# A change to a kernel

A Trainium2 kernel in raw Bass. Each change is traced through the code before it is run; then its result is given, and at the end why.

## The inputs

The reference program's inputs, by name, type and shape:

~~~text
x: float32 [8, 112, 1024]
ctx_4096: float32 [8, 375, 1024]
L0_attn_W_in: float32 [4096, 1024]
L0_attn_conv_w: float32 [2048, 4]
L0_attn_conv_b: float32 [2048]
L0_attn_W_x: float32 [96, 2048]
L0_attn_W_dt: float32 [2048, 64]
L0_attn_b_dt: float32 [2048]
L0_attn_A_log: float32 [2048, 16]
L0_attn_D: float32 [2048]
L0_attn_W_out: float32 [1024, 2048]
L0_ffn_router_weight: float32 [64, 1024]
L0_ffn_router_bias: float32 [64]
L0_ffn_expert_bias: float32 [64, 1024]
~~~

## The kernel

This version passes the check below. Parts that the changes do not touch are left out, as marked.

~~~python
import concourse.bass as bass
from concourse import mybir
from contextlib import ExitStack
F32 = mybir.dt.float32
F32R = mybir.dt.float32r
ALU = mybir.AluOpType
ACT = mybir.ActivationFunctionType
AX = mybir.AxisListType
B, L, H = 8, 112, 1024
DI, NS, R, KC = 2048, 16, 64, 4
SK = 375
E = 64
P = 128
G, GB = 2, 4
GT = GB * L
NI, NK = DI // P, H // P
NQ, QI = 4, 4
QD = QI * P
SSM = R + 2 * NS
SC = SK // 3
LN_EPS, RMS_EPS = 1e-5, 1e-6
LAG = 2
STEPS = NS * GB
EARLY = 4
LATE = 2
LOG_EXP = "natural_log_exp_and_others"
def quad_plan(it):
    g, dq = it // NQ, it % NQ
    y = [("y", (it - 1) // NQ, (it - 1) % NQ, i) for i in range(QI)] if it else []
    dt = [("dt", (it + 1) // NQ, (it + 1) % NQ, i) for i in range(QI)] if it < G * NQ - 1 else []
    gates = [("gate", g, QI * dq + i) for i in range(QI)]
    if it == NQ - 1:
        return [(y[i], 3 + i, 3 + i) for i in range(QI)] + [
            (("ssm", 1), 12, 23), (("ssm_tokens", 1), 25, 25), (gates[0], 28, 33), (("ssm_back", 1), 36, 36)] + [
            (dt[i], 38 + i, 38 + i) for i in range(QI)] + [
            (gates[1], 42, 48), (gates[2], 50, 56), (gates[3], 58, 63)]
    if it == NQ:
        return [(y[i], 3 + i, 3 + i) for i in range(QI)] + [
            (gates[0], 8, 14), (gates[1], 16, 22), (dt[0], 23, 23), (dt[1], 24, 24), (gates[2], 26, 32),
            (dt[2], 33, 33), (dt[3], 34, 34), (gates[3], 36, 42), (("out", 1, 0), 44, 50), (("out", 1, 1), 52, 58)]
    first = EARLY + QI * it if g == 0 else 2 + QI * (it - NQ - 1)
    jobs = [("out" if g else "x", g, first + i) for i in range(QI)] + gates
    small = {1: y[:2], 2: y[2:], 3: dt[:2], 4: dt[2:]}
    plan = []
    for p, job in enumerate(jobs):
        two = small.get(p, [])
        plan += [(what, 8 * p + i, 8 * p + i) for i, what in enumerate(two)]
        plan += [(job, 8 * p + (2 if two else 1), 8 * p + 7)]
    return plan
PLAN = [quad_plan(it) for it in range(G * NQ)]
ACC_ORDER = ([("x", 0, i) for i in range(EARLY)] + [what for plan in PLAN for what, _, _ in plan] +
             [("out", 1, NI - LATE + i) for i in range(LATE)])
RING = []
for _what in [("ssm", 0)] + ACC_ORDER:
    if _what[0] == "ssm":
        RING += [("W_x", _what[1], 0), ("W_x", _what[1], 1)]
    elif _what[0] in ("x", "gate", "out"):
        RING += [_what]
WEIGHT_USE = {_what: _n for _n, _what in enumerate(RING)}
MISC = {_what: _n for _n, _what in enumerate(
    [("ssm", 0), ("ssm_tokens", 0), ("ssm_back", 0)] + [("dt", 0, 0, i) for i in range(QI)] +
    [what for what in ACC_ORDER if what[0] not in ("x", "gate", "out")] +
    [("y", G - 1, NQ - 1, i) for i in range(QI)])}
def matmul_steps(first, last, count):
    return [last - (count - 1 - k) * (last - first + 1) // count for k in range(count)]
FROM_PE = {}
for _it, _plan in enumerate(PLAN):
    for _what, _, _last in _plan:
        FROM_PE.setdefault(_it * STEPS + _last + 2, []).append(_what)
def job_bank(what):
    kind, i = what[0], what[-1]
    return (i + 1) % 2 if kind in ("y", "dt") else {"ssm": 0, "ssm_tokens": 1, "ssm_back": 0}[kind]
def y_pairs(it):
    return (2, 3, 4, 5) if it in (NQ - 1, NQ) else (6, 7, 10, 11)
def y_steps(it):
    return (14, 16, 18, 20) if it in (NQ - 1, NQ) else (17, 20, 24, 28)
def soft_pairs(it):
    return (26, 27, 28, 29) if it == NQ - 1 else (24, 25, 27, 28)
def u_steps(it):
    return (54, 57, 60, 62) if it == NQ - 1 else (51, 54, 58, 61)
def soft_at(it):
    return 10 if it == NQ - 1 else 9
def tail_uses():
    order = []
    for g in range(G):
        for what, parts in (("out", 2), ("xT1", 2), ("scores", 1), ("eT", 1), ("pv", 2), ("xT2", 2), ("logits", 1),
                            ("wT", 1), ("mix", 2)):
            order += [(what, b, k) for b in range(GB * g, GB * (g + 1)) for k in range(parts)]
    return order
TAIL = tail_uses()
TAIL_AT = {what: n for n, what in enumerate(TAIL)}
def decoder_layer(nc, x, ctx, ctx_t, w_in, w_out, w_x, w_dt, conv_w, conv_b, b_dt, a_log, d_skip,
                  w_router, b_router, e_bias, out):
    bc_rows = nc.dram_tensor("bc_rows", (G, 2 * NS, GT), F32, kind="Internal").ap()
    with ExitStack() as stack:
        def sb(name, shape, dtype=F32):
            return stack.enter_context(nc.sbuf_tensor(name, shape, dtype))
        def bank(name):
            return stack.enter_context(nc.psum_tensor(name, [P, 512], F32))
        def sem(name):
            return stack.enter_context(nc.semaphore(name))
        xs = sb("xs", [P, G, NI, GT])
        xnT = sb("xnT", [P, NK, B * L])
        c_region = sb("c_region", [P, NS * GT])
# ... lines 105 to 129 left out
        w_first = arena[:, 0:4 * NK * P].rearrange("p (s n) -> p s n", s=4)
        dt = arena[:, 0:2 * QI * GT].rearrange("p (s i t) -> p s i t", s=2, i=QI)
        decay = arena[:, 2 * QI * GT:].rearrange("p (s b i t) -> p s b i t", s=2, b=GB, i=QI)
        u = u_region[:, :].rearrange("p (s i t) -> p s i t", s=2, i=QI)
# ... lines 134 to 142 left out
        kv = arena[0:SC, 0:2 * 3 * H].rearrange("p (s c n) -> p s c n", s=2, c=3)
        xs_free = xs[:, 0, :, :].rearrange("p i t -> p (i t)")
        xt = [xs_free[0:L, s * H:(s + 1) * H] for s in range(GB)]
        xn = [xs_free[0:L, (GB + s) * H:(GB + s + 1) * H] for s in range(GB - 1)] + [tmp[0:L, 0:H]]
# ... lines 147 to 154 left out
        Y = [bank(f"y{b}") for b in range(GB)]
        BB = bank("b")
        DB = [bank(f"drive{k}") for k in range(2)]
        ACC = bank("acc")
        TB = Y + [ACC, DB[1]]
        OB = [BB, DB[0]]
# ... lines 161 to 196 left out
        dt_ready = sem("dt_ready")
        u_ready = sem("u_ready")
# ... lines 199 to 236 left out
        TAIL_READ = {"out": (x1_added, 2), "xT1": (q1_ready, 2), "scores": (e_ready, 1), "eT": (eT_ready, 1),
                     "pv": (x2_added, 2), "xT2": (q2_ready, 2), "logits": (er_ready, 1), "wT": (wT_ready, 1),
                     "mix": (mixed, 2)}
        def read_of(what):
            kind, g, i = what[0], what[1], what[-1]
            it = NQ * g + what[2] if len(what) == 4 else 0
            return {"x": (raw_copied, i + 1), "gate": (gate_raw, NI * g + i + 1), "out": (o_copied, i + 1),
                    "y": (y_copied, QI * it + i + 1) if it < G * NQ - 1 else (y_skip, QI * it + i + 1),
                    "dt": (lin_done, QI * it + i + 1), "ssm": (ssm_rows, 2 * g + 1),
                    "ssm_tokens": (ssm_chain, 7 * g + 1), "ssm_back": (ssm_rows, 2 * g + 2)}[kind]
        def source(n):
            kind, g, i = RING[n]
            return {"x": w_in[i, :, :], "gate": w_in[(NI + i) % (2 * NI), :, :], "out": w_out[i, :, :],
                    "W_x": w_x[i % 2, :, :]}[kind]
        block = stack.enter_context(nc.Block())
        @block.sync
        def _(sp):
            def load_x(b):
                sp.dma_start(xt0[b % 4], x[b, :, :]).then_inc(x_in[b % 4], 16)
            def load_first(i):
                sp.dma_start(w_first[:, i % 4, :], w_in[i, :, :]).then_inc(wf_in[i % 4], 16)
            def load_weights(n, weights):
                if n >= 2:
                    sp.wait_ge(w_used, n - 1)
                sp.dma_start(wr[:, n % 2, 0:weights.shape[1]], weights).then_inc(w_in_sem[n % 2], 16)
            def load_wdt(it):
                if it >= 2:
                    sp.wait_ge(misc_full, MISC[("dt", (it - 2) // NQ, (it - 2) % NQ, QI - 1)] + 1)
                dq = it % NQ
                sp.dma_start(wdt[:, it % 2, :], w_dt[:, dq * QD:(dq + 1) * QD]).then_inc(wdt_in[it % 2], 16)
            def load_b(state):
                if state >= 2:
                    sp.wait_ge(b_full, state - 1)
                sp.dma_start(b_ring[:, state % 2, :],
                             bc_rows[state // (NQ * NS), state % NS, :].partition_broadcast(P))\
                  .then_inc(b_in[state % 2], 16)
# ... lines 273 to 290 left out
            def store_bc(g):
                sp.wait_ge(ssm_rows, 2 * g + 2)
                sp.dma_start(bc_rows[g, :, :], ssm_t[R:SSM, :]).then_inc(bc_stored, 16)
                sp.wait_ge(bc_stored, 16 * (g + 1))
            def load_c(g, k):
                if g:
                    sp.wait_ge(hc_done, (NQ - 1) * STEPS + 4 * (k + 1) * GB)
                part = bc_rows[g, NS + 4 * k:NS + 4 * k + 4, :].rearrange("n t -> (n t)")
                sp.dma_start(c_region[:, 4 * k * GT:4 * (k + 1) * GT], part.partition_broadcast(P)).then_inc(c_in[k], 16)
# ... lines 300 to 308 left out
            for it in range(G * NQ):
                for n in range(NS):
                    if n == 0 and 1 <= it < G * NQ - 1:
                        load_wdt(it + 1)
                    if it == NQ - 1 and n == 10:
                        store_bc(1)
                    if it * NS + n + 2 < G * NQ * NS:
                        load_b(it * NS + n + 2)
                    if it == NQ - 1 and n in (11, 12, 13):
                        load_c(1, n - 11)
                    if it == NQ and n == 0:
                        load_c(1, 3)
                    for step in range(it * STEPS + n * GB, it * STEPS + (n + 1) * GB):
# ... lines 322 to 329 left out
            def load_kT(b):
                if b >= 2:
                    sp.wait_ge(tail_full, TAIL_AT[("scores", b - 2, 0)] + 1)
                sp.dma_start(kT[:, b % 2, :, :], ctx_t[b, :, :, :]).then_inc(t_kT[b % 2], 16)
            def load_kv(b):
                if b >= 2:
                    sp.wait_ge(tail_full, TAIL_AT[("pv", b - 2, 1)] + 1)
                sp.dma_start(kv[:, b % 2, :, :], ctx[b, :, :].rearrange("(c p) n -> p c n", p=SC))\
                  .then_inc(t_kv[b % 2], 16)
            def load_rows(b):
                sp.dma_start(xt[b % GB], x[b, :, :]).then_inc(t_x[b % GB], 16)
# ... lines 341 to 374 left out
                sp.wait_ge(t_out[s], 32)
        @block.gpsimd
        def _(pool):
            pool.memset(ident[:, :], 0.0).then_inc(ident_ok, 1)
            pool.memset(ones[:, :], 1.0)
            pool.memset(eps_ln[:, :], LN_EPS).then_inc(ident_ok, 1)
            pool.wait_ge(ident_ok, 2)
            pool.affine_select(out=ident[:, :], in_=ident[:, :], compare_op=ALU.not_equal, fill=1.0, base=0,
                               pattern=[[-1, P]], channel_multiplier=1).then_inc(ident_ok, 1)
            pool.wait_ge(xf_full, NI)
            pool.memset(decay[:, :, :, :, 0:1].rearrange("p s b i t -> p (s b i) t"), 0.0).then_inc(zero_cols, 1)
            def dt_times_x(it, i):
                g, dq = it // NQ, it % NQ
                pool.wait_ge(dt_ready, QI * it + i + 1)
                if it >= 2:
                    pool.wait_ge(drive_done, (it - 1) * STEPS)
                pool.tensor_tensor(u[:, it % 2, i, :], dt[:, it % 2, i, :], xs[:, g, QI * dq + i, :],
                                   ALU.mult).then_inc(u_ready, 1)
            def y_gate(it, i):
                g, dq = it // NQ, it % NQ
                pool.wait_ge(y_skip, QI * it + i + 1)
                pool.wait_ge(gate_silu, it + 1)
                col = xs[:, g, QI * dq + i, :]
                pool.tensor_tensor(col, col, gate[:, i, :], ALU.mult).then_inc(y_ready, 1)
            for i in range(QI):
                dt_times_x(0, i)
            for it in range(G * NQ):
                g, dq = it // NQ, it % NQ
                for n in range(NS):
                    if dq == 0 and n % 4 == 0:
                        pool.wait_ge(c_in[n // 4], 16 * (g + 1))
                    for b in range(GB):
                        q = n * GB + b
                        if it and q in y_steps(it):
                            y_gate(it - 1, y_steps(it).index(q))
                        if it < G * NQ - 1 and q in u_steps(it):
                            dt_times_x(it + 1, u_steps(it).index(q))
                        pool.wait_ge(scan_done, it * STEPS + q + 1)
                        c_n = c_bc[:, n, b * L:(b + 1) * L].unsqueeze(1).to_broadcast([P, QI, L])
                        pool.tensor_tensor(h[:, b, :, :], h[:, b, :, :], c_n, ALU.mult).then_inc(hc_done, 1)
            for i in range(QI):
                y_gate(G * NQ - 1, i)
        @block.scalar
        def _(act):
            def norm_scale(s, count, mv, lv, rs):
                act.wait_ge(mv, count)
                act.activation(stats[:, s, 14:15], stats[:, s, 13:14], ACT.Ln, bias=eps_ln[0:L, :]).then_inc(lv, 1)
                act.wait_ge(lv, count)
                act.activation(stats[:, s, 15:16], stats[:, s, 14:15], ACT.Exp, scale=-0.5).then_inc(rs, 1)
            def conv_start(psum, i, g):
                act.activation(xs[:, g, i, :], psum[:, 0:GT], ACT.Identity,
                               bias=cb[:, i:i + 1], scale=cw[:, i, KC - 1:KC]).then_inc(conv_started, 1)
            def norm_columns(b):
                for half in range(2):
                    act.wait_ge(lnT_full, 2 * b + half + 1)
                    act.copy(xnT[:, 4 * half:4 * half + 4, b * L:(b + 1) * L],
                             Y[2 + half][:, 0:4 * L].rearrange("p (k t) -> p k t", k=4)).then_inc(lnT_used, 1)
# ... lines 432 to 440 left out
            for i in range(NI):
# ... lines 442 to 447 left out
                else:
                    done = range(GB) if i == GB else range(i - 1, i)
                    act.wait_ge(conv_chain, 3 * i)
                    part = xs[:, 0, done[0]:i, :]
                    act.activation(part, part, ACT.Silu).then_inc(x_silu, len(done))
            act.wait_ge(conv_chain, 3 * NI)
            part = xs[:, 0, NI - 1, :]
            act.activation(part, part, ACT.Silu).then_inc(x_silu, 1)
            act.preload_act_table_set(LOG_EXP)
            def ssm_copy(g, back=False):
                what = ("ssm_back" if back else "ssm", g)
                act.wait_ge(misc_full, MISC[what] + 1)
                act.copy(ssm_t[:, :], (ACC if g else DB[job_bank(what)])[0:SSM, 0:GT]).then_inc(ssm_rows, 1)
            def ssm_square(g):
                act.wait_ge(ssm_chain, 7 * g + 1)
                act.activation(tok_sq, tok, ACT.Square).then_inc(sq_ready, 1)
            def ssm_scale(g):
                act.wait_ge(ms_ready, g + 1)
                act.activation(ms[:, :, :], ms[:, :, :], ACT.Ln).then_inc(ms_log, 1)
                act.wait_ge(ms_log, g + 1)
                act.activation(ms[:, :, :], ms[:, :, :], ACT.Exp, scale=-0.5).then_inc(rs_ready, 1)
            def soft_start(it, i):
                g, dq = it // NQ, it % NQ
                what = ("dt", g, dq, i)
                act.wait_ge(misc_full, MISC[what] + 1)
                act.activation(lin[:, i, :], (ACC if it else DB[job_bank(what)])[:, 0:GT], ACT.Identity,
                               bias=bdt[:, QI * dq + i:QI * dq + i + 1]).then_inc(lin_done, 1)
            def soft_abs(it, i=slice(None), count=QI):
                act.wait_ge(lin_done, QI * (it + 1))
                if it >= 2:
                    act.wait_ge(u_ready, QI * (it - 1))
                act.activation(dt[:, it % 2, i, :], lin[:, i, :], ACT.Abs).then_inc(abs_done, count)
            def soft_exp_abs(it, i=slice(None), first=0, count=QI):
                d = dt[:, it % 2, i, :]
                act.wait_ge(abs_done, QI * it + first + count)
                act.activation(d, d, ACT.Exp, scale=-1.0).then_inc(soft_exp, count)
            def soft_log(it, i=slice(None), first=0, count=QI):
                d = dt[:, it % 2, i, :]
                act.wait_ge(soft_exp, QI * it + first + count)
                act.activation(d, d, ACT.Ln, bias=1.0).then_inc(soft_done, count)
            def decay_tile(it, n, i):
                state = it * NS + n
                act.wait_ge(dt_ready, QI * it + i + 1)
                if i == 0:
                    if state >= 2:
                        act.wait_ge(scan_done, GB * (state - 1))
                tile = QI * (it % NQ) + i
                a = act.activation(decay[:, state % 2, :, i, 1:L],
                                   dt[:, it % 2, i, :].rearrange("p (b t) -> p b t", b=GB)[:, :, 1:L],
                                   ACT.Exp, scale=a_neg[:, tile, n:n + 1])
                if i == QI - 1:
                    a.then_inc(decay_ready, 1)
            def b_copy(state):
                act.wait_ge(b_in[state % 2], 16 * (state // 2 + 1))
                if state:
                    act.wait_ge(drive_done, GB * state)
                act.copy(BB[:, 0:GT], b_ring[:, state % 2, :]).then_inc(b_full, 1)
            def x_silus(first, last):
                act.wait_ge(conv_chain, 3 * (NI + last))
                part = xs[:, 1, first:last, :]
                act.activation(part, part, ACT.Silu).then_inc(x_silu, last - first)
            def silus(it):
                act.wait_ge(gate_raw, QI * (it + 1))
                act.activation(gate[:, :, :], gate[:, :, :], ACT.Silu).then_inc(gate_silu, 1)
                if it < NQ - 1:
                    x_silus(EARLY + QI * it if it else 0, EARLY + QI * (it + 1))
                act.preload_act_table_set(LOG_EXP)
            def y_rows(it):
                act.wait_ge(dt_ready, QI * (it + 1))
                for b in range(GB):
                    act.wait_ge(yT_done, (it + 1) * STEPS - GB + b + 1)
                    act.copy(y_t[:, b, :], Y[b][0:L, :]).then_inc(y_out, 1)
# ... lines 520 to 538 left out
            def y_copy(it, i):
                g = it // NQ
                act.wait_ge(misc_full, MISC[("y", g, it % NQ, i)] + 1)
                if i >= 2:
                    act.wait_ge(y_skip, QI * it + i - 1)
                elif it:
                    act.wait_ge(y_skip, QI * it)
                act.copy(y_side[:, i % 2, :], ACC[:, 0:GT]).then_inc(y_copied, 1)
            def small_copy(what):
                kind, g, dq, i = what
                (y_copy if kind == "y" else soft_start)(NQ * g + dq, i)
            def from_pe(step):
                for what in FROM_PE.get(step, []):
                    if what[0] == "y":
                        y_copy(NQ * what[1] + what[2], what[3])
                    elif what[0] == "dt":
                        soft_start(NQ * what[1] + what[2], what[3])
                    elif what[0] in ("ssm", "ssm_back"):
                        ssm_copy(1, what[0] == "ssm_back")
                    elif what[0] != "ssm_tokens":
                        projected(what)
# ... lines 560 to 580 left out
            for it in range(G * NQ):
                for n in range(NS):
                    step = it * STEPS + n * GB
                    more = n < NS - 1 or it < last
                    from_pe(step)
                    if it in (NQ - 1, NQ) and n == 2:
                        silus(it - 1)
                    for i in range(QI):
                        if more:
                            decay_tile(it + (n + 1) // NS, (n + 1) % NS, i)
                        if i == 1:
                            from_pe(step + 1)
                    if it == 0 and n == 0:
                        projected(("x", 0, EARLY - 1))
                    from_pe(step + 2)
                    if more:
                        b_copy(it * NS + n + 1)
                    from_pe(step + 3)
                    if it == NQ - 1 and n == 7:
                        ssm_square(1)
                        ssm_scale(1)
                    if it < last and n == soft_at(it):
                        soft_abs(it + 1)
                    if it < last and n == soft_at(it) + 1:
                        soft_exp_abs(it + 1)
                    if it < last and n == soft_at(it) + 2:
                        soft_log(it + 1)
                    if n == 0 and it:
                        y_rows(it - 1)
                    if it and it not in (NQ - 1, NQ) and n == 2:
                        silus(it - 1)
            for step in range(G * NQ * STEPS, G * NQ * STEPS + 2):
                from_pe(step)
            y_rows(last)
            silus(last)
            for i in range(LATE):
                projected(("out", 1, NI - LATE + i))
            def out_columns(ho):
                act.wait_ge(w_used, len(RING) + 2 * (ho + 1))
                act.copy(xnT[:, ho, GT:2 * GT], OB[ho % 2][:, 0:GT]).then_inc(o_cols, 1)
            def columns(what, b, ready):
                for half in range(2):
                    n = TAIL_AT[(what, b, half)]
                    act.wait_ge(tail_full, n + 1)
                    act.copy(q_b[b % GB][:, 4 * half:4 * half + 4, :],
                             TB[n % 6][:, 0:4 * L].rearrange("p (k t) -> p k t", k=4)).then_inc(ready, 1)
            for g in range(G):
                batches = range(GB * g, GB * (g + 1))
                fill = (lambda k: out_columns(k)) if g == 0 else (lambda k: None)
                fill(0)
                for b in batches:
                    norm_scale(b % GB, b + 1, mv1, lv1, rs1)
                for b in batches:
                    columns("xT1", b, q1_ready)
                fill(1)
                for b in batches:
                    n = TAIL_AT[("scores", b, 0)]
                    act.wait_ge(max_ready, b + 1)
                    act.activation(e_b[b % GB], TB[n % 6][0:L, 0:SK], ACT.Exp, bias=sm[:, b % GB, 0:1],
                                   accum_out=sm[:, b % GB, 1:2]).then_inc(e_ready, 1)
                fill(2)
                for b in batches:
                    n = TAIL_AT[("eT", b, 0)]
                    act.wait_ge(tail_full, n + 1)
                    act.copy(eT[b % GB], TB[n % 6][0:SC, 0:3 * L].rearrange("p (c t) -> p c t", c=3))\
                       .then_inc(eT_ready, 1)
                fill(3)
                fill(4)
                for b in batches:
                    norm_scale(b % GB, b + 1, mv2, lv2, rs2)
                for b in batches:
                    columns("xT2", b, q2_ready)
                fill(5)
                for b in batches:
                    n = TAIL_AT[("logits", b, 0)]
                    act.wait_ge(rmax_ready, b + 1)
                    act.activation(e_r[b % GB], TB[n % 6][0:L, 0:E], ACT.Exp, bias=sm[:, b % GB, 3:4],
                                   accum_out=sm[:, b % GB, 4:5]).then_inc(er_ready, 1)
                fill(6)
                for b in batches:
                    n = TAIL_AT[("wT", b, 0)]
                    act.wait_ge(tail_full, n + 1)
                    act.copy(rT[b % GB], TB[n % 6][0:E, 0:L]).then_inc(wT_ready, 1)
                fill(7)
        @block.tensor
        def _(pe):
            def transpose(o, i, last=True, start=True):
                k = i.shape[0]
                return pe.matmul(o, lhsT=i, rhs=ident[0:k, 0:k], start=start, stop=last, is_transpose=True)
            def norm_turn(b):
                pe.wait_ge(xn_ready, b + 1)
                if b:
                    pe.wait_ge(lnT_used, 2 * b)
                for half in range(2):
                    for k in range(4):
                        last = transpose(Y[2 + half][:, k * L:(k + 1) * L],
                                         xn0[b % 3][:, (4 * half + k) * P:(4 * half + k + 1) * P])
                    last.then_inc(lnT_full, 1)
# ... lines 679 to 681 left out
            def small(what):
                if what in ACC_ORDER:
                    pe.wait_ge(*read_of(ACC_ORDER[ACC_ORDER.index(what) - 1]))
                    return ACC
                m = MISC[what]
                if what[0] == "y" and what[-1] < 2:
                    pe.wait_ge(scan_done, G * NQ * STEPS)
                elif m >= 2:
                    pe.wait_ge(*read_of(list(MISC)[m - 2]))
                return DB[job_bank(what)]
            def ssm_product(g, i):
                bank_ = small(("ssm", g)) if i == 0 else ACC if g else DB[job_bank(("ssm", g))]
# ... lines 694 to 697 left out
                last = pe.matmul(bank_[0:SSM, 0:GT], lhsT=wr[:, n % 2, (i % 8) * SSM:(i % 8 + 1) * SSM],
                                 rhs=xs[:, g, i, :], start=(i == 0), stop=(i == NI - 1))
                if i == 7:
                    last.then_inc(w_used, 1)
# ... lines 702 to 705 left out
            def ssm_tokens(g):
                bank_ = small(("ssm_tokens", g))
                pe.wait_ge(ssm_rows, 2 * g + 1)
                for b in range(GB):
                    last = transpose(bank_[0:L, b * SSM:(b + 1) * SSM], ssm_t[:, b * L:(b + 1) * L])
                last.then_inc(misc_full, 1)
            def ssm_back(g):
                bank_ = small(("ssm_back", g))
                pe.wait_ge(nrm_ready, g + 1)
                for b in range(GB):
                    last = transpose(bank_[0:SSM, b * L:(b + 1) * L], nrm[:, g, b, :])
                last.then_inc(misc_full, 1)
            def dt_tile(it, i):
                bank_ = small(("dt", it // NQ, it % NQ, i))
                pe.wait_ge(wdt_in[it % 2], 16 * (it // 2 + 1))
                pe.matmul(bank_[:, 0:GT], lhsT=wdt[:, it % 2, i * P:(i + 1) * P], rhs=ssm_t[0:R, :],
                          start=True, stop=True).then_inc(misc_full, 1)
            def y_tile(it, i):
                bank_ = small(("y", it // NQ, it % NQ, i))
                pe.wait_ge(y_out, GB * (it + 1))
                for b in range(GB):
                    last = transpose(bank_[:, b * L:(b + 1) * L], y_t[:, b, i * P:(i + 1) * P])
                last.then_inc(misc_full, 1)
            def sum_states(step):
                it, n, b = step // STEPS, step % STEPS // GB, step % GB
                pe.wait_ge(hc_done, step + 1)
                if n == 0 and it:
                    pe.wait_ge(y_out, GB * (it - 1) + b + 1)
                for i in range(QI):
                    last = transpose(Y[b][0:L, i * P:(i + 1) * P], h[:, b, i, :],
                                     last=(n == NS - 1 and i == QI - 1), start=(n == 0 and i == 0))
                last.then_inc(yT_done, 1)
            def projection(what, k):
                kind, g, i = what
                n = WEIGHT_USE[what]
                if k == 0:
                    pe.wait_ge(w_in_sem[n % 2], 16 * (n // 2 + 1))
                    if ACC_ORDER.index(what):
                        pe.wait_ge(*read_of(ACC_ORDER[ACC_ORDER.index(what) - 1]))
                if kind == "out":
                    rhs = xs[:, 0, 8 * (i % 2) + k, :]
                else:
                    half = 1 if kind == "x" else g
                    rhs = xnT[:, k, half * GT:(half + 1) * GT]
                last = pe.matmul(ACC[:, 0:GT], lhsT=wr[:, n % 2, k * P:(k + 1) * P], rhs=rhs,
                                 start=(k == 0), stop=(k == NK - 1))
                if k == NK - 1:
                    last.then_inc(w_used, 1)
            def early(j, ks):
                for k in ks:
                    projection(("x", 0, j), k)
# ... lines 757 to 759 left out
                    pe.wait_ge(lnT_used, 2 * GB)
                if i >= 2:
                    pe.wait_ge(conv_chain, 3 * (i - 1))
                for k in range(NK):
                    last = pe.matmul(Y[i % 2][:, 0:GT], lhsT=w_first[:, i % 4, k * P:(k + 1) * P],
                                     rhs=xnT[:, k, 0:GT], start=(k == 0), stop=(k == NK - 1))
                last.then_inc(xf_full, 1)
                if i < GB:
                    norm_turn(GB + i)
                if i >= GB + 1:
                    for t in (range(3) if i == GB + 1 else range(i - 3, i - 2) if i < NI - 1 else range(i - 3, i - 1)):
                        ssm_product(0, t)
            pe.wait_ge(lnT_used, 2 * B)
            early(0, range(0, 3))
            ssm_product(0, NI - 2)
            ssm_product(0, NI - 1)
            early(0, range(3, 5))
            ssm_tokens(0)
            early(0, range(5, 8))
            ssm_back(0)
            early(1, range(2))
            pe.wait_ge(ssm_rows, 2)
            for i in range(QI):
                dt_tile(0, i)
                early(1, range(2 + i, 3 + i))
            early(1, range(2 + QI, 8))
            early(2, range(8))
            early(3, range(8))
            for it in range(G * NQ):
                for q in range(STEPS):
                    step = it * STEPS + q
                    if step >= LAG:
                        sum_states(step - LAG)
                    for what, first, last in PLAN[it]:
                        kind = what[0]
                        if kind in ("x", "out", "gate"):
                            for k, at in enumerate(matmul_steps(first, last, NK)):
                                if at == q:
                                    projection(what, k)
                        elif kind == "ssm":
                            for i, at in enumerate(matmul_steps(first, last, NI)):
                                if at == q:
                                    ssm_product(1, i)
                        elif first == q and kind == "ssm_tokens":
                            ssm_tokens(1)
                        elif first == q and kind == "ssm_back":
                            ssm_back(1)
                        elif first == q:
                            (y_tile if kind == "y" else dt_tile)(NQ * what[1] + what[2], what[3])
            for step in range(G * NQ * STEPS - LAG, G * NQ * STEPS):
                sum_states(step)
            for i in range(LATE):
                for k in range(NK):
                    projection(("out", 1, NI - LATE + i), k)
            for i in range(QI):
                y_tile(NQ * G - 1, i)
            def output_tile(ho):
                if ho >= 2:
                    pe.wait_ge(o_cols, ho - 1)
                for hf in range(2):
                    n = len(RING) + 2 * ho + hf
                    pe.wait_ge(w_in_sem[n % 2], 16 * (n // 2 + 1))
                    for k in range(8):
                        last = pe.matmul(OB[ho % 2][:, 0:GT], lhsT=wr[:, n % 2, k * P:(k + 1) * P],
                                         rhs=xs[:, 1, 8 * hf + k, :], start=(hf == 0 and k == 0),
                                         stop=(hf == 1 and k == 7))
                    last.then_inc(w_used, 1)
            def tail_bank(what, b, part=0):
                n = TAIL_AT[(what, b, part)]
                if n >= 6:
                    w, bb, k = TAIL[n - 6]
                    read, parts = TAIL_READ[w]
                    pe.wait_ge(read, parts * bb + k + 1)
                return TB[n % 6]
            def turn_rows(what, b, ready):
                pe.wait_ge(ready, b + 1)
                for half in range(2):
                    bank_ = tail_bank(what, b, half)
                    for k in range(4):
                        last = transpose(bank_[:, k * L:(k + 1) * L],
                                         xn[b % GB][:, (4 * half + k) * P:(4 * half + k + 1) * P])
                    last.then_inc(tail_full, 1)
            pe.wait_ge(y_ready, 2 * NQ * QI)
            for g in range(G):
                batches = range(GB * g, GB * (g + 1))
                fill = (lambda k: output_tile(k)) if g == 0 else (lambda k: None)
                pe.wait_ge(*((o_cols, NK) if g else (o_added, NK)))
                for b in batches:
                    for half in range(2):
# ... lines 849 to 851 left out
                        last.then_inc(tail_full, 1)
                fill(0)
                for b in batches:
                    turn_rows("xT1", b, xn1)
                fill(1)
                for b in batches:
                    bank_ = tail_bank("scores", b)
# ... lines 859 to 863 left out
                    last.then_inc(tail_full, 1)
                fill(2)
                for b in batches:
                    bank_ = tail_bank("eT", b)
# ... lines 868 to 870 left out
                    last.then_inc(tail_full, 1)
                fill(3)
                for b in batches:
                    pe.wait_ge(eT_ready, b + 1)
                    pe.wait_ge(t_kv[b % 2], 16 * (b // 2 + 1))
                    for half in range(2):
                        bank_ = tail_bank("pv", b, half)
                        for k in range(3):
                            last = pe.matmul(bank_[0:L, :], lhsT=eT[b % GB][:, k, :],
                                             rhs=kv[:, b % 2, k, half * 512:(half + 1) * 512],
                                             start=(k == 0), stop=(k == 2))
                        last.then_inc(tail_full, 1)
                fill(4)
                for b in batches:
                    turn_rows("xT2", b, xn2)
                fill(5)
                if g == 0:
                    pe.wait_ge(const_in, 16 * 8)
                for b in batches:
                    bank_ = tail_bank("logits", b)
                    pe.wait_ge(q2_ready, 2 * b + 2)
                    for k in range(NK):
                        pe.matmul(bank_[0:L, 0:E], lhsT=q_b[b % GB][:, k, :], rhs=rw[:, k, :],
                                  start=(k == 0), stop=False)
                    pe.matmul(bank_[0:L, 0:E], lhsT=ones[:, :], rhs=rb[:, :], start=False, stop=True)\
                      .then_inc(tail_full, 1)
                fill(6)
                for b in batches:
                    bank_ = tail_bank("wT", b)
                    pe.wait_ge(wr_ready, b + 1)
                    transpose(bank_[0:E, 0:L], w_r[b % GB]).then_inc(tail_full, 1)
                fill(7)
                for b in batches:
                    pe.wait_ge(wT_ready, b + 1)
                    for half in range(2):
                        bank_ = tail_bank("mix", b, half)
                        pe.matmul(bank_[0:L, :], lhsT=rT[b % GB], rhs=eb[0:E, half * 512:(half + 1) * 512],
                                  start=True, stop=True).then_inc(tail_full, 1)
        @block.vector
        def _(dve):
            def link(ins, chain, count):
                count[0] += 1
                ins.then_inc(chain, 1)
                dve.wait_ge(chain, count[0])
            ln_count = [0]
            conv_count = [0]
            tail_count = [0]
            def norm_stats(rows, s, ready, chain, count):
                for half in range(2):
                    dve.bn_stats(stats[:, s, 6 * half:6 * half + 6],
                                 rows[:, half * 512:(half + 1) * 512]).then_inc(chain, 1)
                count[0] += 2
                dve.wait_ge(chain, count[0])
                dve.bn_aggr(stats[:, s, 12:14], stats[:, s, 0:12]).then_inc(ready, 1)
            def norm_apply(normed, rows, s, count, rs, ready):
                dve.wait_ge(rs, count)
                dve.tensor_scalar(normed, rows, stats[:, s, 12:13], stats[:, s, 15:16],
                                  ALU.subtract, ALU.mult).then_inc(ready, 1)
            def row_stats(b):
                s = b % 4
                dve.wait_ge(x_in[s], 16 * (b // 4 + 1))
                if b >= 4:
                    dve.wait_ge(xn_ready, b - 3)
                norm_stats(xt0[s], s, mv_ready, ln_chain, ln_count)
            def row_apply(b):
                if b >= 3:
                    dve.wait_ge(lnT_full, 2 * (b - 2))
                norm_apply(xn0[b % 3], xt0[b % 4], b % 4, b + 1, rstd_ready, xn_ready)
            def conv(psum, i, g):
                dve.wait_ge(conv_started, NI * g + i + 1)
                col = xs[:, g, i, :].rearrange("p (b t) -> p b t", b=GB)
                raw = psum[:, 0:GT].rearrange("p (b t) -> p b t", b=GB)
                for back in range(1, KC):
                    ins = dve.scalar_tensor_tensor(col[:, :, back:L], raw[:, :, 0:L - back],
                                                   cw[:, i, KC - 1 - back:KC - back], col[:, :, back:L],
                                                   ALU.mult, ALU.add)
                    link(ins, conv_chain, conv_count)
            row_stats(0)
# ... lines 949 to 957 left out
            dve.wait_ge(a_exp, 1)
            dve.tensor_scalar(a_neg[:, :, :], a_neg[:, :, :], -1.0, None, ALU.mult).then_inc(a_ready, 1)
            ssm_count = [0]
            parts = ((0, R), (R, R + NS), (R + NS, SSM))
            def ssm_rows_copy(g):
                dve.wait_ge(misc_full, MISC[("ssm_tokens", g)] + 1)
                tokens = (ACC if g else DB[1])[0:L, 0:GB * SSM]
                dve.tensor_copy(tok, tokens.rearrange("p (b d) -> p b d", b=GB)).then_inc(ssm_chain, 1)
                ssm_count[0] += 1
            def ssm_means(g):
                dve.wait_ge(sq_ready, g + 1)
                for k, (a, z) in enumerate(parts):
                    link(dve.reduce_sum(ms[:, k, :], tok_sq[:, :, a:z], AX.X), ssm_chain, ssm_count)
                link(dve.tensor_scalar(ms[:, 0, :], ms[:, 0, :], 1.0 / R, RMS_EPS, ALU.mult, ALU.add),
                     ssm_chain, ssm_count)
                dve.tensor_scalar(ms[:, 1:3, :], ms[:, 1:3, :], 1.0 / NS, RMS_EPS, ALU.mult, ALU.add)\
                   .then_inc(ms_ready, 1)
            def ssm_divide(g):
                dve.wait_ge(rs_ready, g + 1)
                for k, (a, z) in enumerate(parts):
                    ins = dve.tensor_tensor(nrm[:, g, :, a:z], tok[:, :, a:z],
                                            ms[:, k, :].unsqueeze(2).to_broadcast([L, GB, z - a]), ALU.mult)
                    if k < 2:
                        link(ins, ssm_chain, ssm_count)
                ins.then_inc(nrm_ready, 1)
            def soft_add(it, i):
                dve.wait_ge(soft_done, QI * it + i + 1)
                d = dt[:, it % 2, i, :]
                dve.scalar_tensor_tensor(d, lin[:, i, :], 0.0, d, ALU.max, ALU.add).then_inc(dt_ready, 1)
            def y_tile(it, i):
                g, dq = it // NQ, it % NQ
                tile = QI * dq + i
                col = xs[:, g, tile, :]
                if it < G * NQ - 1:
                    dve.wait_ge(y_copied, QI * it + i + 1)
                    y = y_side[:, i % 2, :]
                else:
                    dve.wait_ge(misc_full, MISC[("y", g, dq, i)] + 1)
                    y = DB[job_bank(("y", g, dq, i))][:, 0:GT]
                dve.scalar_tensor_tensor(col, col, dsk[:, tile:tile + 1], y, ALU.mult, ALU.add).then_inc(y_skip, 1)
            def output_add(ho):
                dve.wait_ge(o_copied, 2 * ho + 2)
                col = xnT[:, ho, 0:GT]
                dve.tensor_tensor(col, col, raw[:, :], ALU.add).then_inc(o_added, 1)
            def drive(it, n, b):
                step = it * STEPS + n * GB + b
                if b == 0:
                    dve.wait_ge(b_full, it * NS + n + 1)
                if step >= 2:
                    dve.wait_ge(scan_done, step - 1)
                b_n = BB[:, b * L:(b + 1) * L].unsqueeze(1).to_broadcast([P, QI, L])
                dve.tensor_tensor(DB[b % 2][:, 0:QI * L].rearrange("p (i t) -> p i t", i=QI),
                                  u[:, it % 2, :, b * L:(b + 1) * L], b_n, ALU.mult).then_inc(drive_done, 1)
            def scan(it, n, b):
                step = it * STEPS + n * GB + b
                if b == 0:
                    dve.wait_ge(decay_ready, it * NS + n + 1)
                if step >= 4:
                    dve.wait_ge(yT_done, step - 3)
                dve.wait_ge(drive_done, step + 1)
                dve.tensor_tensor_scan(h[:, b, :, :].rearrange("p i t -> p (i t)"),
                                       decay[:, (it * NS + n) % 2, b, :, :].rearrange("p i t -> p (i t)"),
                                       DB[b % 2][:, 0:QI * L], 0.0, ALU.mult, ALU.add)\
                   .then_inc(scan_done, 1)
            def tap(i, back, g=1):
                if back == 1:
                    dve.wait_ge(conv_started, NI * g + i + 1)
                else:
                    dve.wait_ge(conv_chain, 3 * (NI * g + i) + back - 1)
                col = xs[:, g, i, :].rearrange("p (b t) -> p b t", b=GB)
                before = raw[:, :].rearrange("p (b t) -> p b t", b=GB)
                dve.scalar_tensor_tensor(col[:, :, back:L], before[:, :, 0:L - back],
                                         cw[:, i, KC - 1 - back:KC - back], col[:, :, back:L],
                                         ALU.mult, ALU.add).then_inc(conv_chain, 1)
            def beside(it, pair):
                if it == 0 and 2 <= pair < 2 + KC - 1:
                    tap(EARLY - 1, pair - 1)
                for q, plan in enumerate(PLAN):
                    for (kind, _, *i), _, last in plan:
                        back = it * STEPS // 2 + pair - (q * STEPS + last + 2) // 2
                        if kind == "x" and 1 <= back < KC:
                            tap(i[0], back)
                        if kind == "out" and i[0] % 2 and back == 1:
                            output_add(i[0] // 2)
                if it and pair in y_pairs(it):
                    y_tile(it - 1, y_pairs(it).index(pair))
                if it < G * NQ - 1 and pair in soft_pairs(it):
                    soft_add(it + 1, soft_pairs(it).index(pair))
                if it == NQ - 1 and pair == 13:
                    ssm_rows_copy(1)
                if it == NQ - 1 and pair == 15:
                    ssm_means(1)
                if it == NQ - 1 and pair == 16:
                    ssm_divide(1)
            dve.wait_ge(zero_cols, 1)
            ssm_rows_copy(0)
            ssm_means(0)
            ssm_divide(0)
            for i in range(2):
                for back in range(1, KC):
                    tap(i, back)
            for i in range(QI):
                soft_add(0, i)
            for back in range(1, KC):
                tap(2, back)
            for it in range(G * NQ):
                dve.wait_ge(u_ready, QI * (it + 1))
                for n in range(NS):
                    for pair in range(2):
                        for b in (2 * pair, 2 * pair + 1):
                            drive(it, n, b)
                        for b in (2 * pair, 2 * pair + 1):
                            scan(it, n, b)
                        beside(it, 2 * n + pair)
            output_add(NI // 2 - 1)
            for i in range(QI):
                y_tile(NQ * G - 1, i)
            for g in range(G):
                batches = range(GB * g, GB * (g + 1))
                for b in batches:
                    s = b % GB
                    dve.wait_ge(t_x[s], 16 * (g + 1))
                    for half in range(2):
                        n = TAIL_AT[("out", b, half)]
                        part = xt[s][:, half * 512:(half + 1) * 512]
                        dve.wait_ge(tail_full, n + 1)
                        dve.tensor_tensor(part, part, TB[n % 6][0:L, :], ALU.add).then_inc(x1_added, 1)
                    dve.wait_ge(x1_added, 2 * b + 2)
                    norm_stats(xt[s], s, mv1, tail_chain, tail_count)
                for b in batches:
                    norm_apply(xn[b % GB], xt[b % GB], b % GB, b + 1, rs1, xn1)
                for b in batches:
                    n = TAIL_AT[("scores", b, 0)]
                    dve.wait_ge(tail_full, n + 1)
                    dve.reduce_max(sm[:, b % GB, 0:1], TB[n % 6][0:L, 0:SK], AX.X, negate=True).then_inc(max_ready, 1)
                for b in batches:
                    dve.wait_ge(e_ready, b + 1)
                    link(dve.reciprocal(sm[:, b % GB, 2:3], sm[:, b % GB, 1:2]), tail_chain, tail_count)
                for b in batches:
                    s = b % GB
                    for half in range(2):
                        n = TAIL_AT[("pv", b, half)]
                        part = xt[s][:, half * 512:(half + 1) * 512]
                        dve.wait_ge(tail_full, n + 1)
                        dve.scalar_tensor_tensor(part, TB[n % 6][0:L, :], sm[:, s, 2:3], part,
                                                 ALU.mult, ALU.add).then_inc(x2_added, 1)
                    dve.wait_ge(x2_added, 2 * b + 2)
                    norm_stats(xt[s], s, mv2, tail_chain, tail_count)
# ... lines 1106 to 1111 left out
                for b in batches:
# ... lines 1113 to 1118 left out
                    link(dve.reciprocal(sm[:, s, 5:6], sm[:, s, 4:5]), tail_chain, tail_count)
                    dve.tensor_scalar(w_r[s], w_r[s], sm[:, s, 5:6], -1.0, ALU.mult, ALU.mult).then_inc(wr_ready, 1)
                for b in batches:
                    s = b % GB
                    dve.wait_ge(wr_ready, b + 1)
                    dve.reduce_sum(sm[:, s, 6:7], w_r[s], AX.X).then_inc(wsum_ready, 1)
                    dve.wait_ge(wsum_ready, b + 1)
                    dve.scalar_tensor_tensor(xt[s], xn[s], sm[:, s, 6:7], xt[s], ALU.mult, ALU.add)\
                       .then_inc(x3_ready, 1)
                for b in batches:
# ... lines 1129 to 1135 left out
def kernel(**inputs):
# ... lines 1137 to 1140 left out
    def tiles(w, rows):
        o, i = w.shape
        return w.reshape(o // rows, rows, i // 1024, 8, P).transpose(0, 2, 4, 3, 1).reshape(-1, P, 8 * rows)
    def channels(v):
        return v.reshape(NI, P, -1).transpose(1, 0, 2)
    arrays = {
        "x": a["x"],
# ... lines 1148 to 1164 left out
    args = [nc.dram_tensor(k, v.shape, F32, kind="ExternalInput").ap() for k, v in arrays.items()]
    args.append(nc.dram_tensor("out", (B, L, H), F32, kind="ExternalOutput").ap())
    decoder_layer(nc, *args)
    r = run_bass_kernel_spmd(nc, [arrays], core_ids=[0])
    return r.results[0]["out"]
~~~

## The check

Each version is built for the chip and then run in the instruction-level simulator with its race detector on. The run must end, and the outputs must be finite and agree with the reference within bounds. A version can fail by a data race, a semaphore race, a deadlock, NaN or inf, wrong values, a read of memory that it has not written, or a refusal by the build. The simulator fills memory that was never written with NaN and refuses most reads of bytes that still belong to an earlier tile.

## Change 1, to the kernel above

~~~diff
--- before.py
+++ after.py
@@ -22,6 +22,13 @@
 LAG = 2
 STEPS = NS * GB
 EARLY = 4
+GAP = 1
+GAP2 = 2
+YP = (6, 7, 10, 11)
+YS = (17, 20, 24, 28)
+SP_ = (24, 25, 27, 28)
+US = (51, 54, 58, 61)
+SILU = 2
 LATE = 2
 LOG_EXP = "natural_log_exp_and_others"
 def quad_plan(it):
@@ -45,7 +52,7 @@
     for p, job in enumerate(jobs):
         two = small.get(p, [])
         plan += [(what, 8 * p + i, 8 * p + i) for i, what in enumerate(two)]
-        plan += [(job, 8 * p + (2 if two else 1), 8 * p + 7)]
+        plan += [(job, 8 * p + (GAP2 if two else GAP), 8 * p + 7)]
     return plan
 PLAN = [quad_plan(it) for it in range(G * NQ)]
 ACC_ORDER = ([("x", 0, i) for i in range(EARLY)] + [what for plan in PLAN for what, _, _ in plan] +
@@ -71,13 +78,13 @@
     kind, i = what[0], what[-1]
     return (i + 1) % 2 if kind in ("y", "dt") else {"ssm": 0, "ssm_tokens": 1, "ssm_back": 0}[kind]
 def y_pairs(it):
-    return (2, 3, 4, 5) if it in (NQ - 1, NQ) else (6, 7, 10, 11)
+    return (2, 3, 4, 5) if it in (NQ - 1, NQ) else YP
 def y_steps(it):
-    return (14, 16, 18, 20) if it in (NQ - 1, NQ) else (17, 20, 24, 28)
+    return (14, 16, 18, 20) if it in (NQ - 1, NQ) else YS
 def soft_pairs(it):
-    return (26, 27, 28, 29) if it == NQ - 1 else (24, 25, 27, 28)
+    return (26, 27, 28, 29) if it == NQ - 1 else SP_
 def u_steps(it):
-    return (54, 57, 60, 62) if it == NQ - 1 else (51, 54, 58, 61)
+    return (54, 57, 60, 62) if it == NQ - 1 else US
 def soft_at(it):
     return 10 if it == NQ - 1 else 9
 def tail_uses():
@@ -396,8 +403,6 @@
                 pool.wait_ge(gate_silu, it + 1)
                 col = xs[:, g, QI * dq + i, :]
                 pool.tensor_tensor(col, col, gate[:, i, :], ALU.mult).then_inc(y_ready, 1)
-            for i in range(QI):
-                dt_times_x(0, i)
             for it in range(G * NQ):
                 g, dq = it // NQ, it % NQ
                 for n in range(NS):
@@ -607,7 +612,7 @@
                         soft_log(it + 1)
                     if n == 0 and it:
                         y_rows(it - 1)
-                    if it and it not in (NQ - 1, NQ) and n == 2:
+                    if it and it not in (NQ - 1, NQ) and n == SILU:
                         silus(it - 1)
             for step in range(G * NQ * STEPS, G * NQ * STEPS + 2):
                 from_pe(step)
@@ -781,8 +786,7 @@
             pe.wait_ge(ssm_rows, 2)
             for i in range(QI):
                 dt_tile(0, i)
-                early(1, range(2 + i, 3 + i))
-            early(1, range(2 + QI, 8))
+            early(1, range(2, 8))
             early(2, range(8))
             early(3, range(8))
             for it in range(G * NQ):
@@ -811,8 +815,9 @@
             for i in range(LATE):
                 for k in range(NK):
                     projection(("out", 1, NI - LATE + i), k)
-            for i in range(QI):
-                y_tile(NQ * G - 1, i)
+                if i == 0:
+                    for t in range(QI):
+                        y_tile(NQ * G - 1, t)
             def output_tile(ho):
                 if ho >= 2:
                     pe.wait_ge(o_cols, ho - 1)
@@ -899,13 +904,13 @@
                     bank_ = tail_bank("wT", b)
                     pe.wait_ge(wr_ready, b + 1)
                     transpose(bank_[0:E, 0:L], w_r[b % GB]).then_inc(tail_full, 1)
-                fill(7)
                 for b in batches:
                     pe.wait_ge(wT_ready, b + 1)
                     for half in range(2):
                         bank_ = tail_bank("mix", b, half)
                         pe.matmul(bank_[0:L, :], lhsT=rT[b % GB], rhs=eb[0:E, half * 512:(half + 1) * 512],
                                   start=True, stop=True).then_inc(tail_full, 1)
+                fill(7)
         @block.vector
         def _(dve):
             def link(ins, chain, count):
@@ -1058,6 +1063,9 @@
                     tap(i, back)
             for i in range(QI):
                 soft_add(0, i)
+            for i in range(QI):
+                dve.wait_ge(dt_ready, i + 1)
+                dve.tensor_tensor(u[:, 0, i, :], dt[:, 0, i, :], xs[:, 0, i, :], ALU.mult).then_inc(u_ready, 1)
             for back in range(1, KC):
                 tap(2, back)
             for it in range(G * NQ):
@@ -1069,9 +1077,9 @@
                         for b in (2 * pair, 2 * pair + 1):
                             scan(it, n, b)
                         beside(it, 2 * n + pair)
-            output_add(NI // 2 - 1)
             for i in range(QI):
                 y_tile(NQ * G - 1, i)
+            output_add(NI // 2 - 1)
             for g in range(G):
                 batches = range(GB * g, GB * (g + 1))
                 for b in batches:
~~~

### Trace

1. Hunks in order.
 - Constants `GAP`, `GAP2`, `YP`, `YS`, `SP_`, `US`, `SILU` replace literals in `quad_plan`, `y_pairs`, `y_steps`, `soft_pairs`, `u_steps` and the `silus` test.
 - Pool loses `dt_times_x(0, i)`, which wrote `u[:, 0]` and raised `u_ready` to 4.
 - PE: `early(1, range(2 + i, 3 + i))` no longer sits between the four `dt_tile(0, i)`; touches ACC and the DB banks.
 - PE: the last four `y_tile` move between late projections ("out",1,14) and ("out",1,15).
 - PE: `fill(7)` moves behind the mix matmuls; touches DB[0], `w_used`.
 - DVE gains four products into `u[:, 0]` with `u_ready`.
 - DVE: `output_add(7)` moves behind `y_tile(7, i)`.

2. Constants. `GAP` 1 and `GAP2` 2 equal the old `2 if two else 1`. `YP`, `YS`, `SP_`, `US` and `SILU` repeat the old numbers. PLAN, RING, MISC and FROM_PE stay identical. `SP_` does not shadow the sync argument `sp`.

3. New writer of `u[:, 0]`: are its operands ready? Trip i=0 waits `dt_ready` 1, raised by the DVE's own `soft_add(0, 0)`; trip 3 waits 4. The Trainium skill warns that the pipeline flush does not make a same-engine read after write safe, and this explicit wait supplies the needed semaphore. The read of `xs[:, 0, i, :]` needs the SiLU result. The removed Pool code relied on exactly `dt_ready` i+1, and the DVE waits the same value, so it inherits every ordering that increment carries: SiLU, ssm, dt matmul, `lin`, `soft_done`. The same holds for whatever used `u_region` before. The three operands are SBUF tensors of shape [128, 448], start at partition 0, and suit a DVE `tensor_tensor`.

4. Does the drive see it? `dve.wait_ge(u_ready, QI * (it + 1))` asks for 4 at it=0, after the fourth product's increment. No other engine has to act for that value, so no cycle arises. For it=1 it asks 8: four from the DVE plus four from Pool's `dt_times_x(1, i)`; the total at it=7 is 32, as before.

5. `u_ready` now has two incrementing engines. Can a Pool increment stand in for a DVE one? Pool's first is `dt_times_x(1, 0)`, which waits `dt_ready` 5. That comes from `soft_add(1, 0)` in `beside(0, 24)`, issued after the DVE passed `u_ready` 4. So increments 1 to 4 are complete before increment 5 can start. ACT's `soft_abs(2)` waits `u_ready` 4, which only the DVE's four can meet; `soft_abs(3)` waits 8, which includes all of Pool's it=1 increments. The thresholds are unambiguous.

6. Overwrites. `dt[:, 0]` is rewritten by `soft_abs(2)` behind `u_ready` 4, covering the DVE's reads. `u[:, 0]` is rewritten by `dt_times_x(2, i)` behind `drive_done` 64, and those drives follow the first products by `u_ready` 4. `xs[:, 0, 0..3]` is later written by DVE `y_tile(0, i)`, after that same wait.

7. Waits removed from Pool: four on `dt_ready`. Its next work waits `c_in[0]` 16 and `scan_done` 1. A scan follows drive and `u_ready` 4, therefore `dt_ready` 4; Pool loses no ordering for `h`. Its memset of `decay` keeps `xf_full` and the DVE waits `zero_cols`.

8. PE start. After `early(1, range(2))`, four `dt_tile` run, then k=2..7. The old cover was 2,3,4,5 and 6,7: the same set. ACC keeps its open group with `start` only at k=0, and dt uses DB[1], DB[0], DB[1], DB[0], so no other `start` clears ACC's bits. `dt_tile(0, 2)` has m=5 and waits `lin_done` 1, `dt_tile(0, 3)` waits `lin_done` 2. Could ACT need x1 finished first? In the old order x1's `w_used` also came after `dt_tile(0, 3)`, so such a need would already have blocked; matmuls 2..4 give no increments. Closed.

9. PE end. The nested loop uses `t`, so `i` is not rebound. Order: out 14, y 0..3, out 15. `y_tile(7, 0)` waits `scan_done` 512 and `y_out` 32. ACT's `y_rows(last)` stands before `silus(last)` and `projected` out 14, and depends on `yT_done`, whose `sum_states` were issued earlier. `t`=2 waits `y_skip` 29, from DVE `y_tile(7, 0)`. With the old DVE order that would sit behind `output_add(7)` waiting `o_copied` 16, hence out 15: a cycle. The diff's last hunk puts the y tiles first, so 29 and 30 arrive. Then out 15 waits `o_copied` 15; ACT reaches out 14 after `silus(last)`, which needs `gate_raw` 32 from gates already in PLAN. The body of `projected` is left out; the previous `output_add(6)` runs in `beside` of it=7, since out 13 ends at step 31, so `raw` is freed before this tail.

10. Banks at that end. ACC: PE writes out 15 only after ACT's read of out 14. DB[1] and DB[0]: y 0 and 1 follow the last scan; y 2 and 3 follow the DVE reads of y 0 and 1. The tail waits `y_ready` 32, which implies `y_skip` 32 through `y_gate`, then `o_added` 8, which implies `o_copied` 16. That frees DB[1] as TB[5], ACC as TB[4], and DB[0] for `output_tile(1)`. The DVE adds `raw` into `xnT[:, 7]` before that eighth `o_added`, so moving it does not expose the reader.

11. Can `xs[:, 0]` be refilled by the sync loads of `xt` while out 15 still reads it? The waits ahead of `load_rows` lie in the left-out lines 341 to 374, so nothing can be concluded there.

12. `fill(7)`. ACT order at g=0: wT copies, then `out_columns(7)`. PE now: wT, mix, tile 7. Mix waits `wT_ready`, provided before ACT's fill, and for its seventh and eighth uses waits `mixed` 1 and 2 from the DVE, whose printed g=0 code never asks for tile 7. Tile 7 waits `o_cols` 6, from `out_columns(5)` in ACT's fill(5). It writes OB[1], which is DB[0]; TB holds Y, ACC and DB[1], so mix shares no bank with it. `w_used` order is kept and `tail_full` counts only tail uses. Group 1 waits `o_cols` 8, which ACT gives after tile 7. The loads of its weights depend on `w_used` of earlier tiles; their place on the sync queue is left out.

13. Weighing. The riskiest new access is the DVE's product into `u[:, 0]` with a semaphore shared with Pool; `dve.wait_ge(dt_ready, i + 1)` and the later `u_ready` 4 close it. The moved `y_tile` would cycle without the matching DVE swap, which is present. The residue is the unseen sync waits. The forecast is that the version passes.

Verdict before the run: it passes the check (chance of passing: 87 in 100).

### Result

The version passed the check.

## Why change 1 passed

A near version deadlocked:

~~~text
DeadlockException: Deadlock detected!
simulate(): machine quiescent with 10 timeline(s) still parked — deadlock:
  Core 0: ACT waits for PE, PE waits for DVE, DVE waits for ACT.
  Core 0: ACT is stuck at I-4063 (EventSemaphore, just before kernel.py:545): w_used (Sem126) is 67 and must be >= 68. PE I-8126 (Matmult, kernel.py:757) would add 1, but comes 18 instructions after I-8106, where PE is stuck; 16 more instructions would add to it.
[cut]
~~~

From that version to this one:

~~~diff
--- before.py
+++ after.py
@@ -404,6 +404,4 @@
                 col = xs[:, g, QI * dq + i, :]
                 pool.tensor_tensor(col, col, gate[:, i, :], ALU.mult).then_inc(y_ready, 1)
-            for i in range(QI):
-                dt_times_x(0, i)
             for it in range(G * NQ):
                 g, dq = it // NQ, it % NQ
@@ -789,6 +787,5 @@
             for i in range(QI):
                 dt_tile(0, i)
-                early(1, range(2 + i, 3 + i))
-            early(1, range(2 + QI, 8))
+            early(1, range(2, 8))
             early(2, range(8))
             early(3, range(8))
@@ -1067,4 +1064,7 @@
             for i in range(QI):
                 soft_add(0, i)
+            for i in range(QI):
+                dve.wait_ge(dt_ready, i + 1)
+                dve.tensor_tensor(u[:, 0, i, :], dt[:, 0, i, :], xs[:, 0, i, :], ALU.mult).then_inc(u_ready, 1)
             for back in range(1, KC):
                 tap(2, back)
@@ -1078,7 +1078,7 @@
                             scan(it, n, b)
                         beside(it, 2 * n + pair)
-            output_add(NI // 2 - 1)
             for i in range(QI):
                 y_tile(NQ * G - 1, i)
+            output_add(NI // 2 - 1)
             for g in range(G):
                 batches = range(GB * g, GB * (g + 1))
~~~

The riskiest place is the end of the PE stream, where the four last `y_tile(NQ * G - 1, t)` now sit between the projections of ("out", 1, 14) and ("out", 1, 15). The third tile (t=2) goes through `small`, which waits for the read of the first: `y_skip` 29, raised only by the DVE's own `y_tile(7, 0)`. The line that keeps this right is `output_add(NI // 2 - 1)` placed after the DVE's y loop.

In the near version that line stood before the loop. `output_add(7)` waits `o_copied` 16, which ACT raises after ("out", 1, 15); ACT needs that projection's `w_used`; PE issues it only after y tiles 2 and 3, which wait for the DVE. The message reports this ring: ACT waits for PE, PE for DVE, DVE for ACT, with ACT short of `w_used` 68 and PE stuck 18 instructions ahead of the matmul that adds it. The message does not print PE's own wait; `y_skip` 29 is likely it. The message shows the rule at work: each engine runs its stream in order, so the matmul behind PE's stuck instruction cannot run.

The other hunks that differ, the `u` products moved to the DVE and the early matmuls, touch none of these waits.

On a chip. No chip run of this version is shown, and a pass in the simulator leaves that open.

The trace in hindsight. Step 9 decided it: it named the cycle that the old DVE order would make and the hunk that removes it, which the near version's message bears out. Its numbers recount: `y_skip` 29 for t=2, 30 for t=3, `o_copied` 16 for `output_add(7)`, 15 before out 15. Steps 3 to 6 close the shared `u_ready`: 4 from the DVE, 28 from Pool, 32 in all. Step 9 rested partly on the left-out body of `projected`, step 11 on unseen sync waits, and step 12 on the unseen place of the weight loads; the pass settles these for the checker only.

To carry over. When one engine's instructions are moved ahead of a producer, follow each of their waits into the consumer's stream and check that nothing issued before the awaited increment there needs that producer.
